# A change to a kernel

A Trainium2 kernel in raw Bass. Each change is traced through the code before it is run; then its result is given, and at the end why.

## The inputs

From the reference program:

~~~python
kernel_name = 'mk_vit_tower_d2_tok_img512_r4_5cd7cf'
~~~

The reference program's inputs, by name, type and shape:

~~~text
x: float32 [16, 1, 128, 128]
L0_tok_W1_w: float32 [128, 256]
L0_tok_W1_b: float32 [128]
L0_tok_W1_sw: float32 [128, 256]
L0_tok_W1_sb: float32 [128]
L0_tok_W2_w: float32 [128, 256]
L0_tok_W2_b: float32 [128]
L0_tok_W2_sw: float32 [128, 256]
L0_tok_W2_sb: float32 [128]
L0_tok_W3_w: float32 [128, 128]
L0_tok_W3_b: float32 [128]
L0_tok_eps_in1: float32 [256]
L0_tok_eps_out1: float32 [128]
L0_tok_eps_in2: float32 [256]
L0_tok_eps_out2: float32 [128]
L0_attn_qkv: float32 [128, 3, 8, 64]
L0_attn_q_bias: float32 [8, 64]
L0_attn_positional: float32 [64, 8, 64]
L0_attn_out_w: float32 [512, 128]
L0_attn_out_b: float32 [128]
L0_ffn_Wg: float32 [128, 8]
L0_ffn_bg: float32 [8]
L0_ffn_W1: float32 [8, 128, 512]
L0_ffn_b1: float32 [8, 512]
L0_ffn_W2: float32 [8, 512, 128]
L0_ffn_b2: float32 [8, 128]
L1_ffn_Wg: float32 [128, 8]
L1_ffn_W1: float32 [8, 128, 256]
L1_ffn_b1: float32 [8, 256]
L1_ffn_W2: float32 [8, 256, 128]
L1_ffn_b2: float32 [8, 128]
~~~

## The kernel

This version passes the check below. Parts that the changes do not touch are left out, as marked.

~~~python
import numpy as np
import concourse.bass as bass
from concourse import mybir
from contextlib import ExitStack
F32 = mybir.dt.float32
F32R = mybir.dt.float32r
BF16 = mybir.dt.bfloat16
ALU = mybir.AluOpType
ACT = mybir.ActivationFunctionType
AX = mybir.AxisListType
P = 128
B, L, X = 16, 64, 128
TOK = B * L
NT = TOK // P
HALF = TOK // 2
TH = NT // 2
KT = 2
HEADS, HD = 8, 64
NP = HEADS // 2
FREQS = 64
E0, F0 = 8, 512
FT = F0 // P
E1, F1 = 8, 256
CAP = L * 2 // E1
SLOT = 2 * CAP
EPS = 1e-5
MASKED = -1000.0 * HD ** 0.5
NREL = 4
NS = NREL + 2
EO, EI, EOC, BIAS = 0, 256, 260, 262
W3, B3, OB, QB, WO, BG, WG0, WG1 = 0, 128, 256, 384, 388, 900, 908, 916
SMALL = 924
IDENT, PE_, SINS, REV, SLOTS, CONSTS = 0, 128, 256, 320, 328, 360
RAW0 = F0 + FT * X
RAW1 = F1 + 2 * X + 2 + 1
def qkv_bank(n):
    return (0, 1, 2, 3, 5, 6)[n % 6] if n < 12 else (4, 5, 6, 7, 2, 3)[n % 6]
def tower(nc, x_cols, tok_w, tok_eps, qkv_w, pos_w, small, consts, moe0, moe0_b1, moe0_b2, moe1, rel_dram, comb_dram, out):
    names = ["dve_step", "in_tok_w0", "in_tok_w1", "in_eps", "in_x0", "in_x1", "in_small", "in_consts", "in_qkv", "in_pos", "in_moe1",
             "idle_made", "table", "pads_made", "pads_out", "block_zeros", "half_made", "zeros_made",
             "eps_abs", "eps_sqrt", "eps_sign", "eps_root", "noise_outer", "noisy_w", "noisy_b", "pe_bias", "out_bias",
             "gate_full", "inner_full", "gate", "gate_cap", "gate_exp", "gate_log", "gate_sum", "gate_sigmoid",
             "gated_inner", "mixed", "embed_full", "h_ready",
             "ln_stats", "ln_moments", "ln_eps", "ln_rstd", "ln_out",
             "turned", "xt_hi", "xt_lo", "qkv_w_hi", "qkv_w_lo",
             "qkv_full", "q_even", "q_odd", "k_ready", "v_ready", "v_ready_act", "emb_full", "emb_ready",
             "scores_full", "pos_ready", "qk_ready", "rel_added", "row_max", "shifted", "probs", "prob_sum",
             "prob_rsum", "normed", "probs_turned", "probs_t", "heads_full", "heads_t", "mixed_full", "h1_ready",
             "gate_w_hi", "gate_w_lo", "router_full", "router", "combT_full", "combT", "comb_out",
             "w_hi", "w_lo", "p1_full", "silu", "h_hi", "h_lo", "y_full", "y_scaled", "acc", "acc_start",
             "h1_turned", "acc_turned", "h2_ready",
             "x4t", "self_full", "self_max", "self_shift", "self_probs", "self_sum", "self_rsum",
             "self_turned", "self_pt0", "self_pt1", "self_y", "h3_ready",
             "choice_full", "choice", "choice_turned", "choice_t", "top8", "taken", "top", "slots_turned", "onehot", "gated",
             "gather_full", "gathered", "e1_full", "gelu", "e1_y_full", "e1_y", "c_turned", "c_ready",
             "y_turned", "y_ready0", "y_ready1", "h4_full", "h4_ready", "out_done"]
    with ExitStack() as ctx:
        S = {n: ctx.enter_context(nc.semaphore(n)) for n in names}
        for n in range(NREL):
            for kind in ("rel_out", "rel_in"):
                S[kind, n] = ctx.enter_context(nc.semaphore(f"{kind}{n}"))
        for n in range(2):
            for kind in ("in_raw", "in_b1", "in_b2", "in_comb"):
                S[kind, n] = ctx.enter_context(nc.semaphore(f"{kind}{n}"))
        def sb(where, name, *shape, dt=F32):
            return where.enter_context(nc.sbuf_tensor(name, [P, *shape], dt))
        banks = ctx.enter_context(nc.psum_tensor("banks", [P, 8, 512], F32))
        bank = [banks[:, n] for n in range(8)]
        cst = sb(ctx, "cst", CONSTS)
        sml = sb(ctx, "sml", SMALL)
        eps = sb(ctx, "eps", BIAS + 4)
        eps_f = sb(ctx, "eps_f", 3, EOC + 2)
        pe_b3 = sb(ctx, "pe_b3", X)
        h_a = sb(ctx, "h_a", NT, X)
        h_b = sb(ctx, "h_b", NT, X)
        xn = sb(ctx, "xn", NT, X)
        xt_hi = sb(ctx, "xt_hi", TOK, dt=F32R)
# ... lines 78 to 87 left out
        w_lo = [sb(ctx, f"w_lo{j}", 2 * F0, dt=F32R) for j in range(2)]
        wg_hi = sb(ctx, "wg_hi", E0, dt=F32R)
        wg_lo = sb(ctx, "wg_lo", E0, dt=F32R)
        m1 = sb(ctx, "m1", E1, RAW1)
        idle = sb(ctx, "idle", 512, dt=BF16)
        spare = sb(ctx, "spare", 4)
        s_prob = sb(ctx, "s_prob", NT, P)
        ident = cst[:, IDENT:IDENT + P]
        with ExitStack() as tok:
            x_in = sb(tok, "x_in", 2, KT, HALF)
# ... lines 98 to 121 left out
        with ExitStack() as mix:
# ... lines 123 to 125 left out
            comb_bc = [sb(mix, f"comb_bc{j}", TOK) for j in range(2)]
            scaled = sb(mix, "scaled", 2, HALF)
            acc = sb(mix, "acc", 2, HALF)
            rt = sb(mix, "rt", 12, NT * E0)
            comb_t = sb(mix, "comb_t", P)
        with ExitStack() as sec:
            s_shift = sb(sec, "s_shift", NT, L)
            s_pt = sb(sec, "s_pt", NT, P)
            s_row = sb(sec, "s_row", 3, NT)
            x4t = sb(sec, "x4t", NT, P)
# ... lines 136 to 147 left out
        def read_rel(sp, t):
            n, k = t % NREL, t // NREL
            sp.wait_ge(S["rel_out", n], 16 * (k + 1))
            if k:
                sp.wait_ge(S["rel_added"], t - NREL + 1)
            for n2 in range(2):
                sp.dma_start(rel_sb[n2 * L:(n2 + 1) * L, n].rearrange("p b c n -> p b (c n)"),
                             bass.AP(tensor=rel_dram.tensor, offset=n * P * 1024 + n2 * L * 1024 + (L - 1) * NP,
                                     ap=[[1024 - NP, L], [512, 2], [1, 256]])).then_inc(S["rel_in", n], 16)
        @block.sync
        def _(sp):
# ... lines 159 to 177 left out
            def write_rel(t):
                n, k = t % NREL, t // NREL
                sp.wait_ge(S["pos_ready"], t + 1)
                if k:
                    sp.wait_ge(S["rel_in", n], 32 * k)
                sp.dma_start(bass.AP(tensor=rel_dram.tensor, offset=n * P * 1024, ap=[[1024, P], [512, 2], [1, 256]]),
                             pos_sb[:, n].rearrange("p b c n -> p b (c n)")).then_inc(S["rel_out", n], 16)
# ... lines 185 to 199 left out
            sp.wait_ge(S["combT"], 1)
            sp.dma_start(comb_dram, comb_t[0:NT * E0]).then_inc(S["comb_out"], 16)
            sp.wait_ge(S["comb_out"], 16)
            for e in range(E0):
                if e >= 2:
                    sp.wait_ge(S["silu"], 8 * (e - 1))
                    sp.dma_start(b1[e % 2][:], moe0_b1[e]).then_inc(S["in_b1", e % 2], 16)
                    if 4 <= e + 1 < E0:
                        sp.wait_ge(S["w_lo"], e)
                        sp.dma_start(raw[(e + 1) % 2][:], moe0[e + 1]).then_inc(S["in_raw", (e + 1) % 2], 16)
                    sp.wait_ge(S["y_scaled"], 2 + 2 * (e - 1))
                    sp.dma_start(b2s[e % 2][:], moe0_b2[e]).then_inc(S["in_b2", e % 2], 16)
                sp.dma_start(comb_bc[e % 2][:], bass.AP(tensor=comb_dram.tensor, offset=e * TOK, ap=[[0, P], [1, TOK]]))\
# ... lines 213 to 219 left out
        def _(pool):
            pool.memset(mhalf[:], -0.5).then_inc(S["half_made"], 1)
            def rstd_of(k, c):
                cols = slice(c * TH, (c + 1) * TH)
                n = 2 * k + c
                pool.wait_ge(S["ln_moments"], TH * (n + 1))
                pool.tensor_scalar(var_eps[:, k, cols], mv[:, k, cols, 1], EPS, None, ALU.add).then_inc(S["ln_eps"], 1)
                pool.wait_ge(S["ln_eps"], n + 1)
                pool.tensor_tensor(rstd[:, k, cols], var_eps[:, k, cols], mhalf[:, cols], ALU.pow).then_inc(S["ln_rstd"], 1)
# ... lines 229 to 246 left out
            def low_weights(e, j):
                pool.wait_ge(S["w_hi"], e + 1)
                pool.tensor_tensor(w_lo[j][:], raw[j][:], w_hi[j][:].bitcast(F32), ALU.subtract)\
                    .then_inc(S["w_lo"], 1)
            for e in range(2):
                low_weights(e, e)
            for t in range(NT):
                a = score[:, t % NS].rearrange("p n b j -> p (n b) j")
                if t == 6:
                    rstd_of(1, 0)
                pool.wait_ge(S["prob_rsum"], t + 1)
                pool.tensor_tensor(a, a, srow[:, 2, t].unsqueeze(2).broadcast_to([P, 8, L]), ALU.mult)\
                    .then_inc(S["normed"], 1)
            rstd_of(1, 1)
            def accumulate(e, c):
                pool.wait_ge(S["y_scaled"], 2 + 2 * e + c + 1)
                pool.wait_ge(S["acc"], 2 + 2 * e + c)
                pool.tensor_tensor(acc[:, c], acc[:, c], scaled[:, c], ALU.add).then_inc(S["acc"], 1)
            pool.wait_ge(S["acc_start"], 2)
            pool.nop().then_inc(S["acc"], 2)
            accumulate(0, 0)
            with pool.Fori(0, 3) as i:
                for j in (1, 0):
                    low_weights(2 * i + (3 - j), 1 - j)
                    accumulate(2 * i + (1 - j), 1)
                    accumulate(2 * i + (2 - j), 0)
            accumulate(6, 1)
            for c in range(2):
                accumulate(7, c)
            for k in (2, 3):
                for c in range(2):
                    rstd_of(k, c)
            for g in range(4):
                pool.wait_ge(S["onehot"], g + 1)
                pool.tensor_tensor(gated[:, 2 * g:2 * g + 2].rearrange("p t e s -> p (t e) s"),
                                   onehot[:, 2 * g:2 * g + 2].rearrange("p t e s -> p (t e) s"),
                                   choice[:, 2, 2 * g:2 * g + 2].rearrange("p t e -> p (t e)").unsqueeze(2)
                                   .broadcast_to([P, 2 * E1, SLOT]), ALU.mult).then_inc(S["gated"], 1)
        @block.scalar
        def _(act):
            act.wait_ge(S["eps_abs"], 1)
            act.activation(eps_f[:, 2], eps_f[:, 0], ACT.Sqrt).then_inc(S["eps_sqrt"], 1)
            act.wait_ge(S["in_eps"], 16)
            act.activation(eps_f[:, 1], eps[:, 0:BIAS], ACT.Sign).then_inc(S["eps_sign"], 1)
            for c in range(2):
                act.wait_ge(S["gate_cap"], c + 1)
                act.activation(u[:, c], u[:, c], ACT.Exp).then_inc(S["gate_exp"], 1)
            for c in range(2):
                act.wait_ge(S["gate_exp"], c + 1)
                act.activation(softplus[:, c], u[:, c], ACT.Ln, bias=1.0, scale=0.5).then_inc(S["gate_log"], 1)
            for c in range(2):
                act.wait_ge(S["gate_sum"], c + 1)
                act.activation(u[:, c], softplus[:, c], ACT.Sigmoid).then_inc(S["gate_sigmoid"], 1)
            def turned_hi(n, b, cols):
                act.wait_ge(S["turned"], n + 1)
                act.activation(xt_hi[:, cols], bank[b][:], ACT.Copy).then_inc(S["xt_hi"], 1)
            def copy_qk(c):
                for np_ in range(NP):
# ... lines 305 to 311 left out
                for np_ in range(NP):
                    n = 12 * c + NP + np_
                    act.wait_ge(S["qkv_full"], n + 1)
                    act.activation(k_emb[:, np_, c * 8:(c + 1) * 8].rearrange("p b i -> p (b i)"), bank[qkv_bank(n)][:], ACT.Copy)\
                        .then_inc(S["k_ready"], 1)
            def copy_scores(t):
                both = banks[:, 2 * (t % 2):2 * (t % 2) + 2].rearrange("p h (m s j) -> p (h m) s j", m=4, s=2)
                act.wait_ge(S["scores_full"], t + 1)
                if t >= NREL:
                    act.wait_ge(S["rel_out", t % NREL], 16 * (t // NREL))
                act.activation(pos_sb[:, t % NREL].rearrange("p b c n -> p n b c"),
                               both[:, :, 1].rearrange("p (n b) c -> p n b c", n=NP), ACT.Copy).then_inc(S["pos_ready"], 1)
                if t >= NS:
                    act.wait_ge(S["probs_turned"], t - NS + 1)
                act.activation(score[:, t % NS].rearrange("p n b j -> p (n b) j"), both[:, :, 0], ACT.Copy)\
                    .then_inc(S["qk_ready"], 1)
            def exps(t):
                act.wait_ge(S["shifted"], t + 1)
                a = score[:, t % NS].rearrange("p n b j -> p (n b j)")
                act.activation(a, a, ACT.Exp, scale=HD ** -0.5).then_inc(S["probs"], 1)
            for c in range(2):
                act.wait_ge(S["ln_stats"], (c + 1) * TH)
                act.activation(h_a[:, c * TH:(c + 1) * TH].rearrange("p t x -> p (t x)"), bank[5 + c][:], ACT.Copy)\
                    .then_inc(S["h_ready"], 1)
            turned_hi(0, 7, slice(0, HALF))
            copy_qk(0)
            act.wait_ge(S["in_small"], 16)
            act.activation(wg_hi[:], sml[:, WG0:WG0 + E0], ACT.Copy).then_inc(S["gate_w_hi"], 1)
            for e in range(2):
                act.wait_ge(S["in_raw", e], 16)
                act.activation(w_hi[e][:], raw[e][:], ACT.Copy).then_inc(S["w_hi"], 1)
            turned_hi(1, 4, slice(HALF, TOK))
            for t in range(2):
# ... lines 345 to 348 left out
            for t in range(2):
                act.wait_ge(S["qkv_full"], 12 + 2 * NP + t + 1)
                act.activation(v_sb[:, TH + t], bank[qkv_bank(12 + 2 * NP + t)][:], ACT.Copy).then_inc(S["v_ready_act"], 1)
            for t in range(NT + 1):
                if t >= 1:
                    act.wait_ge(S["probs_turned"], t)
                    if t >= 3:
                        act.wait_ge(S["heads_full"], t - 2)
                    act.activation(probs_t[:, (t - 1) % 2].rearrange("p n j -> p (n j)"), bank[4][:], ACT.Copy)\
                        .then_inc(S["probs_t"], 1)
                if t + 1 < NT:
# ... lines 360 to 364 left out
                if t >= 1:
# ... lines 366 to 368 left out
                    for b2 in range(2):
                        act.activation(heads_t[:, (t - 1) % 2, :, b2 * L:(b2 + 1) * L],
                                       bank[5 + b2][:, 0:NP * L].rearrange("p (n i) -> p n i", n=NP), ACT.Copy)\
                            .then_inc(S["heads_t"], 1)
            turned_hi(3, 7, slice(HALF, TOK))
            def silus(e, c, j, first=False):
                if c == 0:
                    act.wait_ge(S["in_b1", j], 8 * (e - j) + 16)
                for ft in range(FT):
                    n = 8 * e + 4 * c + ft
                    act.wait_ge(S["p1_full"], n + 1)
                    if not first:
                        act.wait_ge(S["h_lo"], n - 3)
                    act.activation(hid[:, ft], bank[ft][:], ACT.Silu, bias=b1[j][:, ft:ft + 1]).then_inc(S["silu"], 1)
            def high_weights(e, j):
                act.wait_ge(S["in_raw", j], 8 * (e - j) + 16)
                act.wait_ge(S["y_full"], 2 * e)
                act.activation(w_hi[j][:], raw[j][:], ACT.Copy).then_inc(S["w_hi"], 1)
            silus(0, 0, 0, first=True)
            for c in range(2):
                act.wait_ge(S["h1_turned"], c + 1)
                act.activation(acc[:, c], bank[5 + c][:], ACT.Copy).then_inc(S["acc_start"], 1)
            silus(0, 1, 0)
            act.wait_ge(S["router"], 1)
            act.activation(rt[:, 9, 0:NT], rt[:, 8, 0:NT], ACT.Tanh, scale=0.5).then_inc(S["router"], 1)
            act.wait_ge(S["combT_full"], 1)
            act.activation(comb_t[0:NT * E0], bank[5][0:NT * E0, 0:P], ACT.Copy).then_inc(S["combT"], 1)
            silus(1, 0, 1)
            with act.Fori(0, 3) as i:
                for j in (1, 0):
                    high_weights(2 * i + (3 - j), 1 - j)
                    silus(2 * i + (2 - j), 1, j)
                    silus(2 * i + (3 - j), 0, 1 - j)
            silus(7, 1, 1)
            act.wait_ge(S["half_made"], 1)
            act.activation(spare[:, 0:1], mhalf[:, 0:1], ACT.Exp).then_inc(S["table"], 1)
            def copy_turned(n, b, c):
                act.wait_ge(S["turned"], n + 1)
                act.activation(x4t[:, c * TH:(c + 1) * TH].rearrange("p t j -> p (t j)"), bank[b][:], ACT.Copy)\
                    .then_inc(S["x4t"], 1)
            for c in range(2):
                act.wait_ge(S["ln_stats"], 2 * NT + (c + 1) * TH)
                act.activation(h_a[:, c * TH:(c + 1) * TH].rearrange("p t x -> p (t x)"), bank[4 + c][:], ACT.Copy)\
                    .then_inc(S["h2_ready"], 1)
            for c in range(2):
                copy_turned(4 + c, 6 + c, c)
            act.wait_ge(S["zeros_made"], 1)
            for c in range(2):
                tiles = slice(c * TH, (c + 1) * TH)
                act.wait_ge(S["self_shift"], c + 1)
                for b2 in range(2):
                    rows = slice(b2 * L, (b2 + 1) * L)
                    act.activation(s_prob[rows, tiles, b2 * L:(b2 + 1) * L], s_shift[rows, tiles], ACT.Exp)\
                        .then_inc(S["self_probs"], 1)
            act.wait_ge(S["self_turned"], 1)
            act.activation(s_pt[:, 0:TH].rearrange("p t j -> p (t j)"), bank[2][:], ACT.Copy).then_inc(S["self_pt0"], 1)
            for c in range(2):
                copy_turned(6 + c, c, c)
            act.wait_ge(S["choice"], 1)
            act.activation(choice[:, 1], choice[:, 0], ACT.Exp).then_inc(S["choice"], 1)
            act.wait_ge(S["choice_turned"], 1)
            act.activation(st[0:NT * E1, 0], bank[3][0:NT * E1, 0:P], ACT.Copy).then_inc(S["choice_t"], 1)
            act.activation(spare[:, 1:2], mhalf[:, 0:1], ACT.Gelu).then_inc(S["table"], 1)
            for g in range(4):
                act.wait_ge(S["gather_full"], g + 1)
                act.activation(x_g[:, :, 2 * g:2 * g + 2].rearrange("p e t s -> p t e s"),
                               bank[4 + g][:].rearrange("p (t e s) -> p t e s", t=2, e=E1), ACT.Copy)\
                    .then_inc(S["gathered"], 1)
            def copy_y(eg):
                act.wait_ge(S["y_turned"], 2 * eg + 1)
                act.activation(y_nat[:, 0:TH, eg], bank[6][:].rearrange("p (t x) -> p t x", t=TH), ACT.Copy)\
                    .then_inc(S["y_ready0"], 1)
            for e in range(E1):
                act.wait_ge(S["e1_full"], e + 1)
                if e >= 2:
                    act.wait_ge(S["e1_y_full"], e - 1)
                for ft in range(2):
                    act.activation(hmid[:, e % 2, ft], bank[e % 2][:, ft * NT * SLOT:(ft + 1) * NT * SLOT], ACT.Gelu,
                                   bias=m1[:, e, RAW1 - 3 + ft:RAW1 - 2 + ft]).then_inc(S["gelu"], 1)
                if e == 5:
                    copy_y(0)
            copy_y(1)
        @block.tensor
        def _(pe):
            mm = pe.matmul
            def three(out_, l_hi, l_lo, r_hi, r_lo, start=True, stop=True):
                mm(out_, l_hi, r_hi, start=start, stop=False)
                mm(out_, l_hi, r_lo, start=False, stop=False)
                return mm(out_, l_lo, r_hi, start=False, stop=stop)
            def turn(k, c, b, src):
                for t in range(TH):
                    pe.wait_ge(S["ln_out"], (2 * k + c) * TH + t + 1)
                    last = pe.transpose(bank[b][:, t * P:(t + 1) * P], src[:, c * TH + t], ident)
                last.then_inc(S["turned"], 1)
            def keep_busy(n, b):
                for _ in range(n):
                    mm(bank[b][:], idle[:, 0:P], idle[:], start=True, stop=True)
            pe.wait_ge(S["idle_made"], 1)
            keep_busy(10, 7)
            for layer, full in ((0, "gate_full"), (1, "inner_full")):
                pe.wait_ge(S["noisy_w"], layer + 1)
                for c in range(2):
                    pe.wait_ge(S["in_x0"] if c == 0 else S["in_x1"], 16)
                    for kt in range(KT):
                        last = mm(bank[2 * c + layer][:], wn[:, layer, kt], x_in[:, c, kt], start=kt == 0, stop=kt == KT - 1)
                    last.then_inc(S[full], 1)
            pe.wait_ge(S["in_pos"], 16)
            pe.wait_ge(S["in_consts"], 16)
            for np_ in range(NP):
                last = mm(bank[4][:, np_ * L:(np_ + 1) * L], pw[0:FREQS, np_ * P:(np_ + 1) * P],
                          cst[0:FREQS, SINS:SINS + L], start=True, stop=True)
            last.then_inc(S["emb_full"], 1)
            keep_busy(10, 7)
            pe.wait_ge(S["pe_bias"], 1)
            for c in range(2):
                for t in range(TH):
                    mm(bank[5 + c][:, t * P:(t + 1) * P], ident, pe_b3[:], start=t == 0, stop=False)
            pe.wait_ge(S["in_small"], 16)
            for c in range(2):
                pe.wait_ge(S["mixed"], c + 1)
                for t in range(TH):
                    last = mm(bank[5 + c][:, t * P:(t + 1) * P], mixed[:, c, t * P:(t + 1) * P], sml[:, W3:W3 + X],
                              start=False, stop=t == TH - 1)
                last.then_inc(S["embed_full"], 1)
            def project(c):
# ... lines 494 to 496 left out
                for m in range(12):
                    n = 12 * c + m
                    qkv_bank_free(n)
                    if m < 8:
                        w = slice(m * P, (m + 1) * P)
                        last = three(bank[qkv_bank(n)][:], qw_hi[:, w], qw_lo[:, w], xt_hi[:, cols], xt_lo[:, cols])
                    else:
                        x_ = slice(c * HALF + (m - 8) * P, c * HALF + (m - 7) * P)
                        w = slice(8 * P, 12 * P)
# ... lines 506 to 509 left out
            def qkv_bank_free(n):
# ... lines 511 to 515 left out
                else:
                    m = n - 12
                    if m in (0, 3):
                        pe.wait_ge(S["xt_lo"], 2 if m == 0 else 1)
                    elif m in (4, 5):
                        pe.wait_ge(S["pos_ready"], 2)
# ... lines 522 to 525 left out
                    else:
                        wait_item({1: 10, 2: 11}[m] if m < 6 else n - 6)
            def wait_item(n):
                c, m = n // 12, n % 12
                if m < 4:
                    pe.wait_ge(S["q_even"], 4 * c + m + 1)
                    pe.wait_ge(S["q_odd"], 4 * c + m + 1)
                elif m < 8:
                    pe.wait_ge(S["k_ready"], 4 * c + m - 3)
                elif c and m < 10:
                    pe.wait_ge(S["v_ready_act"], m - 7)
                else:
                    pe.wait_ge(S["v_ready"], 4 * c + m - 7 - 2 * c)
            def scores(t):
# ... lines 540 to 551 left out
                for np_ in range(NP):
                    for b2 in range(2):
                        img = 2 * t + b2
                        o = (np_ % 2 * 2 + b2) * P
                        last = mm(bank[2 * (t % 2) + np_ // 2][:, o:o + P], q_block[:, np_, img].rearrange("p n i -> p (n i)"),
                                  k_emb[:, np_, img::B - img], start=True, stop=True)
                last.then_inc(S["scores_full"], 1)
            keep_busy(10, 7)
            turn(0, 0, 7, xn)
            keep_busy(6, 0)
            project(0)
            pe.wait_ge(S["emb_ready"], 1)
# ... lines 564 to 567 left out
            for t in range(NT + 2):
                if 1 <= t <= NT:
                    pe.wait_ge(S["normed"], t)
                    if t == 1:
                        wait_item(18)
                    else:
                        pe.wait_ge(S["probs_t"], t - 1)
                    for np_ in range(NP):
                        last = pe.transpose(bank[4][:, np_ * P:(np_ + 1) * P],
                                            score[:, (t - 1) % NS, np_].rearrange("p b j -> p (b j)"), ident)
                    last.then_inc(S["probs_turned"], 1)
                if t + NREL < NT:
                    scores(t + NREL)
                if 2 <= t:
                    pe.wait_ge(S["heads_t"], 2 * (t - 1))
                    if t == 2:
                        wait_item(21)
                    else:
                        pe.wait_ge(S["h1_ready"], t - 2)
                    for np_ in range(NP):
                        last = mm(bank[7][:, 0:X], heads_t[:, (t - 2) % 2, np_], sml[:, WO + np_ * X:WO + (np_ + 1) * X],
                                  start=np_ == 0, stop=np_ == NP - 1)
                    last.then_inc(S["mixed_full"], 1)
# ... lines 591 to 593 left out
                if 1 <= t <= NT:
                    pe.wait_ge(S["probs_t"], t)
                    if t > TH:
                        pe.wait_ge(S["v_ready_act"], 2)
                    pe.wait_ge(S["v_ready"], 4 if t <= TH else 6)
                    if t == 1:
                        wait_item(19)
                        wait_item(20)
                    else:
                        pe.wait_ge(S["heads_t"], 2 * (t - 1))
                    for b2 in range(2):
                        keys = slice(b2 * L, (b2 + 1) * L)
                        for np_ in range(NP):
                            for n2 in range(2):
                                h = 2 * np_ + n2
                                last = mm(bank[5 + b2][n2 * L:(n2 + 1) * L, np_ * L:(np_ + 1) * L],
                                          v_sb[keys, t - 1, h * HD:(h + 1) * HD],
                                          probs_t[keys, (t - 1) % 2, np_, n2 * L:(n2 + 1) * L], start=True, stop=True)
                    last.then_inc(S["heads_full"], 1)
            def up(e, c, j, first=False):
                cols = slice(c * HALF, (c + 1) * HALF)
                if c == 0:
                    pe.wait_ge(S["w_lo"], e + 1)
                for ft in range(FT):
                    n = 8 * e + 4 * c + ft
                    if not first:
                        pe.wait_ge(S["silu"], n - 3)
                    elif ft == 2:
                        pe.wait_ge(S["xt_lo"], 3)
                    w = slice(ft * P, (ft + 1) * P)
                    three(bank[ft][:], w_hi[j][:, w], w_lo[j][:, w], xt_hi[:, cols], xt_lo[:, cols])\
                        .then_inc(S["p1_full"], 1)
            def down(e, c, j, first=False):
                pe.wait_ge(S["h_lo"], 8 * e + 4 * c + 4)
                if first:
                    pe.wait_ge(S["acc_start"], 2)
                pe.wait_ge(S["y_scaled"], 2 * e + c + 1)
                for ft in range(FT):
                    w = slice(F0 + ft * X, F0 + (ft + 1) * X)
                    last = three(bank[6 + c][:], w_hi[j][:, w], w_lo[j][:, w], hid_hi[:, c, ft], hid_lo[:, c, ft],
                                 start=ft == 0, stop=ft == FT - 1)
                last.then_inc(S["y_full"], 1)
            pe.nop().then_inc(S["y_full"], 2)
            pe.wait_ge(S["xt_lo"], 3)
            up(0, 0, 0, first=True)
            def turn_h1(c):
                pe.wait_ge(S["h1_ready"], (c + 1) * TH)
                pe.wait_ge(S["heads_t"], 2 * NT)
                for t in range(TH):
                    last = pe.transpose(bank[5 + c][:, t * P:(t + 1) * P], h_b[:, c * TH + t], ident)
                last.then_inc(S["h1_turned"], 1)
            pe.wait_ge(S["gate_w_lo"], 1)
            for t in range(NT):
                if t == TH:
                    turn_h1(0)
                    pe.wait_ge(S["h1_ready"], NT)
                    turn(1, 1, 7, xn)
                    turn_h1(1)
                    pe.wait_ge(S["xt_lo"], 4)
                w = slice(t * P, (t + 1) * P)
                last = three(bank[4][:, t * E0:(t + 1) * E0], xt_hi[:, w], xt_lo[:, w], wg_hi[:], wg_lo[:])
            last.then_inc(S["router_full"], 1)
            up(0, 1, 0)
            down(0, 0, 0, first=True)
            pe.wait_ge(S["acc_start"], 1)
            pe.wait_ge(S["router"], 3)
            pe.transpose(bank[5][0:NT * E0, 0:P], rt[:, 11], ident).then_inc(S["combT_full"], 1)
            up(1, 0, 1)
            down(0, 1, 0)
            with pe.Fori(0, 3) as i:
                for j in (1, 0):
                    e = 2 * i + (2 - j)
                    up(e, 1, j)
                    down(e, 0, j)
                    up(2 * i + (3 - j), 0, 1 - j)
                    down(e, 1, j)
            up(7, 1, 1)
            down(7, 0, 1)
            down(7, 1, 1)
            for c in range(2):
                if c:
                    keep_busy(7, 0)
                pe.wait_ge(S["acc"], 2 + 2 * E0 - 1 + c)
                for t in range(TH):
                    last = pe.transpose(bank[4 + c][:, t * P:(t + 1) * P], acc[:, c, t * P:(t + 1) * P], ident)
                last.then_inc(S["acc_turned"], 1)
            x4f = x4t[:].rearrange("p t j -> p (t j)")
            def self_scores(c):
                pe.wait_ge(S["x4t"], c + 1)
                for t in range(c * TH, (c + 1) * TH):
                    for b2 in range(2):
                        img = slice((2 * t + b2) * L, (2 * t + b2 + 1) * L)
                        o = t % TH * L
                        last = mm(bank[c][b2 * L:(b2 + 1) * L, o:o + L], x4f[:, img], x4f[:, img], start=True, stop=True)
                last.then_inc(S["self_full"], 1)
            keep_busy(7, 0)
            pe.wait_ge(S["y_scaled"], 2 + 2 * E0)
            turn(2, 0, 6, xn)
            keep_busy(2, 0)
            turn(2, 1, 7, xn)
            keep_busy(2, 0)
            self_scores(0)
            self_scores(1)
            keep_busy(3, 6)
            for c in range(2):
                pe.wait_ge(S["self_probs"], 2 * c + 2)
                for t in range(TH):
                    last = pe.transpose(bank[2 + c][:, t * P:(t + 1) * P], s_prob[:, c * TH + t], ident)
                last.then_inc(S["self_turned"], 1)
            for c in range(2):
                pe.wait_ge(S["self_pt0"] if c == 0 else S["self_pt1"], 1)
                for t in range(TH):
                    tt = c * TH + t
                    last = mm(bank[4 + c][:, t * P:(t + 1) * P], s_pt[:, tt], xn[:, tt], start=True, stop=True)
                last.then_inc(S["self_y"], 1)
            def choose(c):
                pe.wait_ge(S["x4t"], 2 + c + 1)
                for t in range(c * TH, (c + 1) * TH):
                    last = mm(bank[2][:, t * E1:(t + 1) * E1], x4t[:, t], sml[:, WG1:WG1 + E1], start=True, stop=True)
                return last
            keep_busy(20, 6)
            turn(3, 0, 0, xn)
            turn(3, 1, 1, xn)
            choose(0)
            choose(1).then_inc(S["choice_full"], 1)
            keep_busy(7, 6)
            pe.wait_ge(S["choice"], 3)
            pe.transpose(bank[3][0:NT * E1, 0:P], choice[:, 2].rearrange("p t e -> p (t e)"), ident)\
                .then_inc(S["choice_turned"], 1)
            keep_busy(11, 6)
            pe.wait_ge(S["top"], 1)
            pe.transpose(bank[2][:, 0:NT * E1], st[0:NT * E1, 5], ident[0:NT * E1, 0:NT * E1]).then_inc(S["slots_turned"], 1)
            keep_busy(4, 7)
            for t in range(NT):
                pe.wait_ge(S["onehot"], 1 + t // 2)
                last = mm(bank[4 + t // 2][:, (t % 2) * 256:(t % 2 + 1) * 256], xn[:, t],
                          onehot[:, t].rearrange("p e s -> p (e s)"), start=True, stop=True)
                if t % 2:
                    last.then_inc(S["gather_full"], 1)
            def turn_gates(g):
                pe.wait_ge(S["gated"], g + 1)
                pe.wait_ge(S["onehot"], 4)
                if g >= 2:
                    pe.wait_ge(S["c_ready"], g - 1)
                for k in range(4):
                    t, eg = 2 * g + k // 2, k % 2
                    last = pe.transpose(bank[2 + g % 2][:, k * P:(k + 1) * P],
                                        gated[:, t, eg * 4:(eg + 1) * 4].rearrange("p e s -> p (e s)"), ident)
                last.then_inc(S["c_turned"], 1)
            def up1(e):
                if e >= 2:
                    pe.wait_ge(S["gelu"], 2 * e - 2)
                for ft in range(2):
                    last = mm(bank[e % 2][:, ft * NT * SLOT:(ft + 1) * NT * SLOT], m1[:, e, ft * P:(ft + 1) * P],
                              x_g[:, e].rearrange("p t s -> p (t s)"), start=True, stop=True)
                last.then_inc(S["e1_full"], 1)
            def down1(e):
                pe.wait_ge(S["gelu"], 2 * e + 2)
                if e >= 2:
                    pe.wait_ge(S["e1_y"], e - 1)
                for ft in range(2):
                    last = mm(bank[4 + e % 2][:, 0:NT * SLOT], m1[:, e, F1 + ft * X:F1 + (ft + 1) * X],
                              hmid[:, e % 2, ft], start=ft == 0, stop=ft == 1)
                last.then_inc(S["e1_y_full"], 1)
            def turn_y(eg):
                pe.wait_ge(S["e1_y"], 4 * (eg + 1))
                for c in range(2):
                    if eg:
                        pe.wait_ge(S["y_ready0"] if c == 0 else S["y_ready1"], 1)
                    for t in range(TH):
                        last = pe.transpose(bank[6 + c][:, t * P:(t + 1) * P],
                                            y_g[:, c * TH + t, eg * 4:(eg + 1) * 4].rearrange("p e s -> p (e s)"), ident)
                    last.then_inc(S["y_turned"], 1)
            def combine(eg, c):
                pe.wait_ge(S["y_ready0"] if c == 0 else S["y_ready1"], eg + 1)
                pe.wait_ge(S["c_ready"], 4)
                for t in range(TH):
                    tt = c * TH + t
                    last = mm(bank[2 + c][:, t * P:(t + 1) * P], c_mat[:, tt, eg], y_nat[:, tt, eg],
                              start=eg == 0 and t == 0, stop=eg == 1 and t == TH - 1)
                return last
# ... lines 775 to 794 left out
        def _(dve):
            steps = [0]
            def link(ins):
                steps[0] += 1
                ins.then_inc(S["dve_step"], 1)
                dve.wait_ge(S["dve_step"], steps[0])
# ... lines 801 to 809 left out
            for layer in range(2):
                dve.wait_ge(S["in_tok_w0"] if layer == 0 else S["in_tok_w1"], 16)
                for kt in range(KT):
                    ei = EI + 2 * layer + kt
# ... lines 814 to 846 left out
            def norm_stats(k, src, t):
                dve.bn_stats(stats[:, k, t], src[:, t]).then_inc(S["ln_stats"], 1)
            def norm_moment(k, t):
                dve.wait_ge(S["ln_stats"], k * NT + t + 1)
                dve.bn_aggr(mv[:, k, t], stats[:, k, t]).then_inc(S["ln_moments"], 1)
            def norm_moments(k, c):
                for t in range(c * TH, (c + 1) * TH):
                    norm_moment(k, t)
            def norm_apply(k, c, src):
                dve.wait_ge(S["ln_rstd"], 2 * k + c + 1)
                for t in range(c * TH, (c + 1) * TH):
                    dve.tensor_scalar(xn[:, t], src[:, t], mv[:, k, t, 0:1], rstd[:, k, t:t + 1], ALU.subtract, ALU.mult)\
                        .then_inc(S["ln_out"], 1)
            def turned_lo(n, b, cols):
                dve.wait_ge(S["xt_hi"], n + 1)
                dve.tensor_tensor(xt_lo[:, cols], bank[b][:], xt_hi[:, cols].bitcast(F32), ALU.subtract)\
                    .then_inc(S["xt_lo"], 1)
# ... lines 864 to 871 left out
            def probs_of(t):
                return score[:, t % NS].rearrange("p n b j -> p (n b) j")
            def add_rel(t):
                dve.wait_ge(S["qk_ready"], t + 1)
                dve.wait_ge(S["rel_in", t % NREL], 32 * (t // NREL + 1))
                dve.tensor_tensor(score[:, t % NS], score[:, t % NS], rel_sb[:, t % NREL].rearrange("p b j n -> p n b j"),
                                  ALU.add).then_inc(S["rel_added"], 1)
            def row_max(t):
                dve.wait_ge(S["rel_added"], t + 1)
                dve.reduce_max(srow[:, 0, t], probs_of(t), AX.X).then_inc(S["row_max"], 1)
            def shift(t):
                dve.wait_ge(S["row_max"], t + 1)
                dve.tensor_tensor(probs_of(t), probs_of(t), srow[:, 0, t].unsqueeze(2).broadcast_to([P, 8, L]), ALU.subtract)\
                    .then_inc(S["shifted"], 1)
            def row_sum(t):
                dve.wait_ge(S["probs"], t + 1)
                dve.reduce_sum(srow[:, 1, t], probs_of(t), AX.X).then_inc(S["prob_sum"], 1)
            def row_recip(t):
                dve.wait_ge(S["prob_sum"], t + 1)
                dve.reciprocal(srow[:, 2, t], srow[:, 1, t]).then_inc(S["prob_rsum"], 1)
            def q_odd(c):
                for np_ in range(NP):
                    n = 12 * c + np_
                    dve.wait_ge(S["qkv_full"], n + 1)
                    dve.tensor_scalar(q_block[L:P, np_, c * 8:(c + 1) * 8, 1, :],
                                      bank[qkv_bank(n)][L:P].rearrange("p (b i) -> p b i", b=8),
                                      sml[L:P, QB + np_:QB + np_ + 1], None, ALU.add).then_inc(S["q_odd"], 1)
            def copy_v(c):
                for t in range(2 * c, TH):
                    n = 12 * c + 2 * NP + t
                    dve.wait_ge(S["qkv_full"], n + 1)
                    dve.tensor_copy(v_sb[:, c * TH + t], bank[qkv_bank(n)][:]).then_inc(S["v_ready"], 1)
# ... lines 904 to 915 left out
            dve.wait_ge(S["gate_w_hi"], 1)
            dve.tensor_tensor(wg_lo[:], sml[:, WG0:WG0 + E0], wg_hi[:].bitcast(F32), ALU.subtract).then_inc(S["gate_w_lo"], 1)
            dve.wait_ge(S["out_bias"], NT)
            for t in range(NT + 2):
# ... lines 920 to 941 left out
            def splits(e, c):
                dve.wait_ge(S["y_full"], 2 * e + c + 1)
                for ft in range(FT + 1):
                    n = 8 * e + 4 * c + ft
                    if ft < FT:
                        dve.wait_ge(S["silu"], n + 1)
                        dve.tensor_copy(hid_hi[:, c, ft], hid[:, ft]).then_inc(S["h_hi"], 1)
                    if ft:
                        dve.wait_ge(S["h_hi"], n)
                        dve.tensor_tensor(hid_lo[:, c, ft - 1], hid[:, ft - 1], hid_hi[:, c, ft - 1].bitcast(F32),
                                          ALU.subtract).then_inc(S["h_lo"], 1)
            dve.nop().then_inc(S["y_scaled"], 2)
            splits(0, 0)
            lg = [rt[:, k].rearrange("p (e t) -> p t e", t=NT) for k in range(12)]
            row = [rt[:, k, 0:NT] for k in range(12)]
            def bc(v):
                return v.unsqueeze(2).broadcast_to([P, NT, E0])
            dve.wait_ge(S["router_full"], 1)
            link(dve.tensor_tensor(lg[0], bank[4][:, 0:NT * E0].rearrange("p (t e) -> p t e", t=NT),
                                           sml[:, BG:BG + E0].unsqueeze(1).broadcast_to([P, NT, E0]), ALU.add))
            rev = cst[:, REV:REV + E0].unsqueeze(1).broadcast_to([P, NT, E0])
            for k, (src, one, top) in enumerate(((0, 2, 6), (3, 4, 7))):
                link(dve.reduce_max(row[top], lg[src], AX.X))
# ... lines 965 to 978 left out
            def scale(e, c, j):
                dve.wait_ge(S["y_full"], 2 + 2 * e + c + 1)
                if c == 0:
                    dve.wait_ge(S["in_comb", j], 8 * (e - j) + 16)
                    dve.wait_ge(S["in_b2", j], 8 * (e - j) + 16)
                dve.wait_ge(S["acc"], 2 * e + c + 1)
                dve.scalar_tensor_tensor(out=scaled[:, c], in0=bank[6 + c][:], scalar=b2s[j][:],
                                         in1=comb_bc[j][:, c * HALF:(c + 1) * HALF], op0=ALU.add, op1=ALU.mult)\
                    .then_inc(S["y_scaled"], 1)
            splits(0, 1)
            splits(1, 0)
# ... lines 990 to 1000 left out
            scale(7, 1, 1)
            for c in range(2):
                dve.wait_ge(S["acc_turned"], c + 1)
                for t in range(TH):
                    dve.bn_stats(stats[:, 2, c * TH + t], bank[4 + c][:, t * X:(t + 1) * X]).then_inc(S["ln_stats"], 1)
                norm_moments(2, c)
            for c in range(2):
                dve.wait_ge(S["h2_ready"], c + 1)
                norm_apply(2, c, h_a)
            def self_front(c):
                tiles = slice(c * TH, (c + 1) * TH)
                sc = bank[c][:, 0:TH * L].rearrange("p (t j) -> p t j", t=TH)
                dve.wait_ge(S["self_full"], c + 1)
                link(dve.reduce_max(s_row[:, 0, tiles], sc, AX.X))
                dve.tensor_tensor(s_shift[:, tiles], sc, s_row[:, 0, tiles].unsqueeze(2).broadcast_to([P, TH, L]), ALU.subtract)\
                    .then_inc(S["self_shift"], 1)
            def self_sum(c):
                tiles = slice(c * TH, (c + 1) * TH)
                dve.wait_ge(S["self_probs"], 2 * c + 2)
                link(dve.reduce_sum(s_row[:, 1, tiles], s_prob[:, tiles], AX.X))
                dve.reciprocal(s_row[:, 2, tiles], s_row[:, 1, tiles]).then_inc(S["self_rsum"], 1)
            self_front(0)
            self_front(1)
            self_sum(0)
            dve.wait_ge(S["self_turned"], 2)
            dve.tensor_copy(s_pt[:, TH:NT].rearrange("p t j -> p (t j)"), bank[3][:]).then_inc(S["self_pt1"], 1)
            self_sum(1)
            for c in range(2):
                dve.wait_ge(S["self_rsum"], c + 1)
                dve.wait_ge(S["self_y"], c + 1)
                for t in range(c * TH, (c + 1) * TH):
                    dve.scalar_tensor_tensor(out=h_b[:, t], in0=bank[4 + c][:, t % TH * P:(t % TH + 1) * P],
                                             scalar=s_row[:, 2, t:t + 1], in1=h_a[:, t], op0=ALU.mult, op1=ALU.add)\
                        .then_inc(S["h3_ready"], 1)
                for t in range(c * TH, (c + 1) * TH):
                    dve.wait_ge(S["h3_ready"], t + 1)
                    norm_stats(3, h_b, t)
                norm_moments(3, c)
            link(dve.memset(st[0:NT * E1, 1], 1.0))
            for c in range(2):
                norm_apply(3, c, h_b)
            dve.wait_ge(S["choice_full"], 1)
            cl = bank[2][:, 0:NT * E1].rearrange("p (t e) -> p t e", t=NT)
            link(dve.reduce_max(crow[:, 0], cl, AX.X))
            dve.tensor_tensor(choice[:, 0], cl, bc(crow[:, 0]), ALU.subtract).then_inc(S["choice"], 1)
            dve.wait_ge(S["choice"], 2)
            link(dve.reduce_sum(crow[:, 1], choice[:, 1], AX.X))
            link(dve.reciprocal(crow[:, 2], crow[:, 1]))
            dve.tensor_tensor(choice[:, 2], choice[:, 1], bc(crow[:, 2]), ALU.mult).then_inc(S["choice"], 1)
            R = slice(0, NT * E1)
# ... lines 1051 to 1076 left out
            def copy_gates(g):
                dve.wait_ge(S["c_turned"], g + 1)
                dve.tensor_copy(c_mat[:, 2 * g:2 * g + 2].rearrange("p t g x -> p (t g x)"), bank[2 + g % 2][:])\
                    .then_inc(S["c_ready"], 1)
            def copy_y(eg):
                dve.wait_ge(S["y_turned"], 2 * eg + 2)
                dve.tensor_copy(y_nat[:, TH:NT, eg], bank[7][:].rearrange("p (t x) -> p t x", t=TH)).then_inc(S["y_ready1"], 1)
# ... lines 1084 to 1112 left out
def kernel(**inputs):
# ... lines 1114 to 1116 left out
    def rows(v):
        return np.broadcast_to(v[None, :], (P, v.shape[0]))
    def parts(w):
        return w.reshape(-1, P, w.shape[-1]).transpose(1, 0, 2).reshape(P, -1)
# ... lines 1121 to 1142 left out
    for name, v in arrays.items():
        arrays[name] = np.ascontiguousarray(v)
        args.append(nc.dram_tensor(name, v.shape, F32, kind="ExternalInput").ap())
    args.append(nc.dram_tensor("rel_dram", (NREL, P, 1024), F32, kind="Internal").ap())
    args.append(nc.dram_tensor("comb_dram", (NT * E0, P), F32, kind="Internal").ap())
    out = nc.dram_tensor("out", (B, L, X), F32, kind="ExternalOutput").ap()
# ... lines 1149 to 1152 left out
~~~

## The check

Each version is built for the chip and then run in the instruction-level simulator with its race detector on. The run must end, and the outputs must be finite and agree with the reference within bounds. A version can fail by a data race, a semaphore race, a deadlock, NaN or inf, wrong values, a read of memory that it has not written, or a refusal by the build. The simulator fills memory that was never written with NaN and refuses most reads of bytes that still belong to an earlier tile.

## Change 1, to the kernel above

~~~diff
--- before.py
+++ after.py
@@ -50,7 +50,7 @@
              "w_hi", "w_lo", "p1_full", "silu", "h_hi", "h_lo", "y_full", "y_scaled", "acc", "acc_start",
              "h1_turned", "acc_turned", "h2_ready",
              "x4t", "self_full", "self_max", "self_shift", "self_probs", "self_sum", "self_rsum",
-             "self_turned", "self_pt0", "self_pt1", "self_y", "h3_ready",
+             "self_turned", "self_pt", "self_y", "h3_ready",
              "choice_full", "choice", "choice_turned", "choice_t", "top8", "taken", "top", "slots_turned", "onehot", "gated",
              "gather_full", "gathered", "e1_full", "gelu", "e1_y_full", "e1_y", "c_turned", "c_ready",
              "y_turned", "y_ready0", "y_ready1", "h4_full", "h4_ready", "out_done"]
@@ -271,8 +271,6 @@
                     accumulate(2 * i + (1 - j), 1)
                     accumulate(2 * i + (2 - j), 0)
             accumulate(6, 1)
-            for c in range(2):
-                accumulate(7, c)
             for k in (2, 3):
                 for c in range(2):
                     rstd_of(k, c)
@@ -420,8 +418,10 @@
                     rows = slice(b2 * L, (b2 + 1) * L)
                     act.activation(s_prob[rows, tiles, b2 * L:(b2 + 1) * L], s_shift[rows, tiles], ACT.Exp)\
                         .then_inc(S["self_probs"], 1)
-            act.wait_ge(S["self_turned"], 1)
-            act.activation(s_pt[:, 0:TH].rearrange("p t j -> p (t j)"), bank[2][:], ACT.Copy).then_inc(S["self_pt0"], 1)
+            for c in range(2):
+                act.wait_ge(S["self_turned"], c + 1)
+                act.activation(s_pt[:, c * TH:(c + 1) * TH].rearrange("p t j -> p (t j)"), bank[2 + c][:], ACT.Copy)\
+                    .then_inc(S["self_pt"], 1)
             for c in range(2):
                 copy_turned(6 + c, c, c)
             act.wait_ge(S["choice"], 1)
@@ -624,11 +624,11 @@
                     three(bank[ft][:], w_hi[j][:, w], w_lo[j][:, w], xt_hi[:, cols], xt_lo[:, cols])\
                         .then_inc(S["p1_full"], 1)
             def down(e, c, j, first=False):
-                pe.wait_ge(S["h_lo"], 8 * e + 4 * c + 4)
                 if first:
                     pe.wait_ge(S["acc_start"], 2)
                 pe.wait_ge(S["y_scaled"], 2 * e + c + 1)
                 for ft in range(FT):
+                    pe.wait_ge(S["h_lo"], 8 * e + 4 * c + ft + 1)
                     w = slice(F0 + ft * X, F0 + (ft + 1) * X)
                     last = three(bank[6 + c][:], w_hi[j][:, w], w_lo[j][:, w], hid_hi[:, c, ft], hid_lo[:, c, ft],
                                  start=ft == 0, stop=ft == FT - 1)
@@ -671,11 +671,14 @@
             down(7, 0, 1)
             down(7, 1, 1)
             for c in range(2):
-                if c:
-                    keep_busy(7, 0)
-                pe.wait_ge(S["acc"], 2 + 2 * E0 - 1 + c)
+                pe.wait_ge(S["acc"], 2 + 2 * (E0 - 1) + c - 1)
                 for t in range(TH):
-                    last = pe.transpose(bank[4 + c][:, t * P:(t + 1) * P], acc[:, c, t * P:(t + 1) * P], ident)
+                    mm(bank[4 + c][:, t * P:(t + 1) * P], acc[:, c, t * P:(t + 1) * P], ident, start=t == 0, stop=False)
+            for c in range(2):
+                pe.wait_ge(S["y_scaled"], 2 + 2 * (E0 - 1) + c + 1)
+                for t in range(TH):
+                    last = mm(bank[4 + c][:, t * P:(t + 1) * P], scaled[:, c, t * P:(t + 1) * P], ident,
+                              start=False, stop=t == TH - 1)
                 last.then_inc(S["acc_turned"], 1)
             x4f = x4t[:].rearrange("p t j -> p (t j)")
             def self_scores(c):
@@ -687,7 +690,6 @@
                         last = mm(bank[c][b2 * L:(b2 + 1) * L, o:o + L], x4f[:, img], x4f[:, img], start=True, stop=True)
                 last.then_inc(S["self_full"], 1)
             keep_busy(7, 0)
-            pe.wait_ge(S["y_scaled"], 2 + 2 * E0)
             turn(2, 0, 6, xn)
             keep_busy(2, 0)
             turn(2, 1, 7, xn)
@@ -701,7 +703,7 @@
                     last = pe.transpose(bank[2 + c][:, t * P:(t + 1) * P], s_prob[:, c * TH + t], ident)
                 last.then_inc(S["self_turned"], 1)
             for c in range(2):
-                pe.wait_ge(S["self_pt0"] if c == 0 else S["self_pt1"], 1)
+                pe.wait_ge(S["self_pt"], c + 1)
                 for t in range(TH):
                     tt = c * TH + t
                     last = mm(bank[4 + c][:, t * P:(t + 1) * P], s_pt[:, tt], xn[:, tt], start=True, stop=True)
@@ -1022,8 +1024,6 @@
             self_front(0)
             self_front(1)
             self_sum(0)
-            dve.wait_ge(S["self_turned"], 2)
-            dve.tensor_copy(s_pt[:, TH:NT].rearrange("p t j -> p (t j)"), bank[3][:]).then_inc(S["self_pt1"], 1)
             self_sum(1)
             for c in range(2):
                 dve.wait_ge(S["self_rsum"], c + 1)
~~~

### Trace

1. The hunks, in order.
 - Names: `self_pt0` and `self_pt1` become `self_pt`.
 - Pool: both `accumulate(7, c)` calls go (`acc`, `scaled`, semaphore `acc`).
 - ACT: copies both halves into `s_pt`, from banks 2 and 3, incrementing `self_pt`.
 - `down`: the single `h_lo` wait becomes one per `ft`.
 - PE tail: transposes of `acc` into banks 4 and 5 become matmuls against `ident`, followed by matmuls of `scaled` into the same columns. One `keep_busy(7, 0)` goes and the `acc` threshold changes.
 - PE: `wait_ge(S["y_scaled"], 2 + 2 * E0)` before `turn(2, 0, 6, xn)` goes.
 - PE: the self-attention product waits on `self_pt`.
 - DVE: the bank 3 copy and its `self_turned` wait go.

2. Does the `acc` count still serve every waiter? `pool.nop().then_inc(S["acc"], 2)` gives 2, and each `accumulate` adds 1. The sequence is (0,0), then six loop bodies giving (0,1),(1,0) up to (5,1),(6,0), then (6,1). That is 14 calls, so the final value is 16. `scale(e, c, j)` waits for `2 * e + c + 1`: (7,0) needs 15 and (7,1) needs 16. Both are reached. The new PE wait is `2 + 2 * (E0 - 1) + c - 1`, which is 15 for c=0 and 16 for c=1. No printed wait asks for 17 or 18 any more.

3. Do 15 and 16 mean the right data? `accumulate(6, 0)` raises 14 to 15 and `accumulate(6, 1)` raises 15 to 16, each after waiting for the preceding value. So at 15 `acc[:, 0]` holds experts 0 to 6, and at 16 `acc[:, 1]` does. No later instruction writes `acc`, so the PE read is stable.

4. Is `scaled` overwritten before Pool has used expert 6? `scale(7, 0)` waits for 15, after `accumulate(6, 0)` completed; `scale(7, 1)` waits for 16. Then `scaled[:, c]` keeps expert 7. PE waits for `2 + 2 * (E0 - 1) + c + 1`, that is 17 and 18. `y_scaled` starts at 2 from the DVE nop and gains 16 in order, so 17 is (7,0) and 18 is (7,1). Pool no longer reads those values, so nothing is lost there.

5. Do the new matmuls compute the transpose plus the sum? With `lhsT` = `acc[:, c, t * P:(t + 1) * P]` of [X, tokens] and `rhs` = `ident`, `lhsT.T @ rhs` is [tokens, X]: the earlier transpose's layout. Both operands are F32 in SBUF, and 128 output columns stay inside one bank.

6. Do the accumulation flags hold? Bank 4: t=0 has `start=True`, t=1..3 have `start=False`, writing columns 0, 128, 256 and 384. By the Trainium skill's PSUM page, `first_mm` clears the written bits of the whole 2 KiB bank on the quadrants written (here all four), and a later matmul without it overwrites where bits are clear. So t=1..3 overwrite whatever bank 4 held, and set bits. The `scaled` pass, all `start=False`, finds every bit set and adds. Could opening bank 5 between the passes clear bank 4? The zero region is only the bank of the output, so no. Each column ends as acc + expert 7, the same sum as before up to fp32 rounding.

7. Are banks 4 and 5 free at the earlier threshold? Bank 4's previous reader is DVE's `lg[0]` link, long before `scale(7, …)`. `acc` at 15 follows `y_scaled` increments later on that DVE queue, after a link wait. Bank 5's previous reader is the ACT `comb_t` copy; it increments `combT`, which the sync queue waits on before writing `comb_dram`, then loading `comb_bc`. `scale` waits on `in_comb`, and `acc` follows it. Both are ordered ahead.

8. What of readers after the tail? `acc_turned` reaches 1 on the last `scaled` matmul of bank 4, and matmuls complete in program order. DVE's `bn_stats` on bank 4 may then run while PE writes bank 5, a different bank. ACT copies bank 4 + c only after `ln_stats` for that half, so it shares no bank with DVE at that time.

9. Can the tail hang? DVE issues `scale(7, 0)` and `scale(7, 1)` before waiting on `acc_turned`. These need `y_full` 17 and 18, from `down(7, 0, 1)` and `down(7, 1, 1)`, issued by PE before the tail. Closed by that order.

10. The removed `y_scaled` wait of 18 protected banks 6 and 7 from `turn(2, …)`. The c=1 trip of the new loop waits for 18 too, and precedes those turns on the PE queue. Bank 0 in `keep_busy(7, 0)`: `down(7, 1, 1)` ended on `h_lo` 64, which follows the last silu that read bank 0. That also closes.

11. `down` per `ft`: the waits are 8e + 4c + 1 to 8e + 4c + 4. In `splits`, the `hid_lo` subtraction of `ft - 1` waits for `h_hi` at n, so each `h_lo` increment follows both `hid_hi` and `hid_lo` of that piece. For (0,0): 1, 2, 3, 4. In the middle trip (3,1): 29 to 32. For (7,1): 61 to 64. The final value equals the old wait, so code after `down` sees the same guarantee. Could starting early block the producer? `splits(e, c)` needs `y_full` of 2e + c + 1, the previous expert's `down` for that half. Its silus need `p1_full` from an `up` already issued. So PE stalled mid-group does not stop DVE. `acc_start` and `y_scaled` still precede the first bank write, so banks 6 and 7 stay protected.

12. `s_pt`: ACT waits for `self_turned` 1 and 2. PE issues both transposes before its first `self_pt` wait; they need `self_probs` 2 and 4, produced earlier on ACT. No cycle arises. PE waits for `self_pt` 1 before `s_pt[:, 0:4]`, and 2 before `s_pt[:, 4:8]`. ACT may read PSUM and write F32 to SBUF, so the operands are legal. Bank 3's later `choice` transpose and bank 2's `choose` sit after those waits on PE.

13. Does DVE lose an order with its `self_turned` wait? Next come `self_sum(1)`, waiting for `self_probs` 4, then `h_b`, waiting for `self_y`; neither touches banks 2 or 3. The new ACT copies precede `copy_turned(6, …)`, whose turns wait on `ln_out`. DVE needs `self_y`, which needs `self_pt` 2, already issued by ACT. No cycle.

14. `sec` is opened after `mix` closes, so its tensors may share bytes with `scaled` and `acc`, which PE now reads in the tail. The first `sec` write shown is `x4t`, after `turned` 5, a PE instruction behind the `scaled` matmuls. `s_shift` follows `self_full`, and `s_pt` follows `self_turned`. All lie downstream of the PE reads. The left-out declarations are not guessed at.

15. The forecast: nothing printed fails. The riskiest new access is PE's late read of `scaled[:, c]` accumulated onto bank 4 + c. It is closed by `pe.wait_ge(S["y_scaled"], 2 + 2 * (E0 - 1) + c + 1)` and by `start=t == 0` on the first pass only. What remains is an unseen line using an old name or count. A pass is expected.

Verdict before the run: it passes the check (chance of passing: 91 in 100).

### Result

The version passed the check.

## Why change 1 passed

A near version deadlocked:

~~~text
DeadlockException: Deadlock detected!
simulate(): machine quiescent with 68 timeline(s) still parked — deadlock:
  core 0 I-170: parked on SemWait { wait: SyncWait { sync_type: semaphore, id: 226, ant_name: Some("h4_ready"), wait_mode: sem_ge_imm, wait_value: Some(1), wait_reg: None }, receive_overhead_ns: 0 }
  core 0 I-1728: parked on SemWait { wait: SyncWait { sync_type: semaphore, id: 188, ant_name: Some("acc"), wait_mode: sem_ge_imm, wait_value: Some(17), wait_reg: None }, receive_overhead_ns: 29 }
[cut]
~~~

From that version to this one:

~~~diff
--- before.py
+++ after.py
@@ -672,5 +672,5 @@
             down(7, 1, 1)
             for c in range(2):
-                pe.wait_ge(S["acc"], 2 + 2 * (E0 - 1) + c)
+                pe.wait_ge(S["acc"], 2 + 2 * (E0 - 1) + c - 1)
                 for t in range(TH):
                     mm(bank[4 + c][:, t * P:(t + 1) * P], acc[:, c, t * P:(t + 1) * P], ident, start=t == 0, stop=False)
~~~

The easiest place to break is the new `acc` threshold. Pool's nop gives 2. The remaining calls are `accumulate(0, 0)`, twelve in the `Fori` loop and `accumulate(6, 1)`, which makes 14, so `acc` stops at 16 once `accumulate(7, c)` is gone. The change asks for `2 + 2 * (E0 - 1) + c - 1`: 15 for c=0 (after `accumulate(6, 0)`) and 16 for c=1 (after `accumulate(6, 1)`).

The near version omitted the `- 1` and asked for 16 and 17. Its message shows an instruction parked on `acc` at 17, which Pool never reaches; this is likely the PE's c=1 wait, since the two versions differ only in that line. The park on `h4_ready` at 1 is most likely downstream of it.

Expert 7 is added instead by the second pass, after `pe.wait_ge(S["y_scaled"], 2 + 2 * (E0 - 1) + c + 1)`, that is 17 and 18. `scale(7, c)` itself waits for `acc` 15 and 16, so `scaled` is not overwritten before Pool has used expert 6. With `start=t == 0` on the first pass only, the PSUM page has the later matmuls overwrite where bits are clear and add where they are set.

The counting rule comes from the code.

The trace in hindsight. The forecast was right. Step 2 decided it by counting 14 `accumulate` calls to a final 16 and the waits 15 and 16; step 4 fixed `y_scaled` at 17 and 18, and step 6 the sum. Step 14 rests partly on left-out declarations of the `sec` buffers, as it says. Step 15's doubt about an unseen line with an old name or count is settled for the simulator by the pass; a run on a chip is not run.

To carry over. When the last updates of a counted accumulation move to another engine, recount the semaphore's final value from its seed and remaining increments, then check that every wait on it asks for no more than that and still implies the data read.
